# A change to a kernel

A Trainium2 kernel in raw Bass. Each change is traced through the code before it is run; then its result is given, and at the end why.

## The inputs

From the reference program:

~~~python
kernel_name = 'mk_adaln_attn_ffn_d2_seqx_r8_f7a60d'
~~~

The reference program's inputs, by name, type and shape:

~~~text
x: float32 [8, 256, 128]
condB_zX: float32 [8]
condB_zY: float32 [8]
condB_zR: float32 [8]
itok_B_0_7: int32 [8]
itok_B_0_2: int32 [8]
L0_attn_in_proj_w: float32 [4, 512, 128]
L0_attn_conv_w: float32 [4, 256, 4]
L0_attn_conv_b: float32 [4, 256]
L0_attn_x_proj_w: float32 [4, 40, 256]
L0_attn_dt_proj_w: float32 [4, 256, 8]
L0_attn_dt_proj_b: float32 [4, 256]
L0_attn_A_log: float32 [4, 256, 16]
L0_attn_D_skip: float32 [4, 256]
L0_attn_out_proj_w: float32 [4, 128, 256]
L0_attn_ln_g: float32 [128]
L0_attn_ln_b: float32 [128]
L0_cond2_W1: float32 [128, 512]
L0_cond2_b1: float32 [512]
L0_cond2_W2: float32 [512, 96]
L0_cond2_b2: float32 [96]
L0_cond2_We: float32 [8, 512, 32]
L0_cond2_be: float32 [8, 32]
L0_ffn_gate_kernel: float32 [128, 8]
L0_ffn_w0: float32 [8, 128, 512]
L0_ffn_w1: float32 [8, 128, 512]
L0_ffn_wo: float32 [8, 512, 128]
L1_cond_W1: float32 [128, 32]
L1_cond_b1: float32 [32]
L1_cond_v: float32 [32]
L1_attn_w_kv_down: float32 [128, 128]
L1_attn_w_kv_up: float32 [128, 2048]
L1_attn_w_q: float32 [128, 1024]
L1_attn_w_out: float32 [1024, 128]
L1_cond2_weight: float32 [8, 128, 128]
L1_cond2_bias: float32 [8, 128]
L1_ffn_w1: float32 [512, 128]
L1_ffn_w2: float32 [128, 512]
~~~

## The kernel

This version passes the check below. Parts that the changes do not touch are left out, as marked.

~~~python
from contextlib import ExitStack
import concourse.bass as bass
from concourse import mybir
F32 = mybir.dt.float32
BF16 = mybir.dt.bfloat16
I32 = mybir.dt.int32
U32 = mybir.dt.uint32
ALU = mybir.AluOpType
ACT = mybir.ActivationFunctionType
AX_X = mybir.AxisListType.X
P = 128
B, S, D = 8, 256, 128
TOK = B * S
NT = TOK // P
HALVES = 2
NS = 16
RANK = 8
TAPS = 4
LAYERS = 4
PAIR = 2 * S
NPAIR = B // 2
SLOTS = LAYERS * NPAIR
LN_EPS = 1e-5
BIG = 1.0e30
FF = 512
FC = FF // P
NE = 8
MC = 96
NH, HS = 16, 64
HD = NH * HS
SCALE = HS ** -0.5
TRI = 3 * P
ROUND = 1.5 * 2 ** 23
RT, RT_DIFF = 18, 12
XPN = 3 * 2 * NS + RANK
BC3 = 3 * 2 * NS
FC_TAP = 0
FC_Z = TAPS * 2 * P
FC_XP = FC_Z + 2 * P
FC_DTB = FC_XP + HALVES * XPN
FC_CB = FC_DTB + HALVES
FC_END = FC_CB + HALVES
SC_D = 0
SC_OUT = HALVES * P
SC_END = SC_OUT + HALVES * P
def wait(eng, sem, value):
    if isinstance(value, int) and value <= 0:
        return
    eng.wait_ge(sem, value)
def program(nc, io, stop_after=None):
    with ExitStack() as ctx:
        def sb(name, shape, dt=F32):
            return ctx.enter_context(nc.sbuf_tensor(name, shape, dt))
        def pb(name, shape, dt=F32):
            return ctx.enter_context(nc.psum_tensor(name, shape, dt))
        sems = {}
        def sem(name):
            if name not in sems:
                sems[name] = ctx.enter_context(nc.semaphore(name))
            return sems[name]
# ... lines 61 to 63 left out
        ps_Y = banks[:, 5, :].rearrange("p (a l) -> p a l", a=2)
        ps_F = [banks[:, 6 + i, :] for i in range(2)]
        ident = sb("ident", [P, P])
        mean_w = sb("mean_w", [P, P])
        ypad = sb("ypad", [P, B, S + 2])
        xs = sb("xs", [P, TOK])
        zb = sb("zb", [P, 3, B])
        lng = sb("lng", [P, 1])
# ... lines 72 to 77 left out
        wF = sb("wF", [P, FC_END])
        wS = sb("wS", [P, SC_END])
# ... lines 80 to 82 left out
        xm = [sb(f"xm{i}", [P, HALVES, PAIR]) for i in range(2)]
# ... lines 84 to 86 left out
        bc = [sb(f"bc{i}", [BC3, PAIR], BF16) for i in range(2)]
        xc = sb("xc", [P, PAIR])
        rstd = sb("rstd", [P, PAIR])
        xn = sb("xn", [P, 2, S + TAPS - 1])
        xh = sb("xh", [P, HALVES, PAIR])
# ... lines 92 to 99 left out
        dt8 = rstd[BC3:BC3 + RANK, :]
# ... lines 101 to 109 left out
        scrF = nc.dram_tensor("scrF", [LAYERS, P, FC_END], F32).ap()
        scrS = nc.dram_tensor("scrS", [LAYERS, P, SC_END], F32).ap()
        out_tok = io["out"].rearrange("b (c p) f -> p (b c) f", p=P)
        x_tok = io["x"].rearrange("b (c p) f -> p (b c) f", p=P)
        def layer_of(ap, L):
            return ap[bass.ds(L, 1)].rearrange("l p n -> (l p) n")
        a_h0, a_h1, a_h2, a_h3, a_dA0, a_dA1, a_Cb0, a_Cb1 = (
            t[:, :, :].rearrange("p a b -> p (a b)") for t in (*h, *dA, *Cb))
        def carve(area, *widths):
            at, got = 0, []
            for w in widths:
                got.append(area[:, at:at + w])
                at += w
            assert at <= area.shape[1], (at, area.shape)
            return got
        def fold(ap, a):
            return ap.rearrange("p (a b) -> p a b", a=a)
# ... lines 127 to 152 left out
        V = fold(V_, 2)
        qT, kT = (fold(t, 8) for t in carve(a_h2, 8 * S, 8 * S))
        Pr = carve(a_h3, *[TRI] * 4)
        PT = carve(a_dA0, *[TRI] * 4)
        sums, inv, negm = (t.rearrange("p (a b) -> p a b", a=2) for t in (ssum, sinv, smx))
# ... lines 158 to 178 left out
        def bank(k, n=512):
            return banks[:, k, 0:n]
        DONE_R = ("res", SLOTS + NPAIR)
        class Chain:
            def __init__(self, e, name, base=0):
                self.e, self.name, self.base, self.k = e, name, base, 0
            def __call__(self, ins):
                self.k += 1
                ins.then_inc(sem(self.name), 1)
            def sync(self):
                self.e.wait_ge(sem(self.name), self.base + self.k)
        def tail_sync(e):
            e.wait_ge(sem(DONE_R[0]), DONE_R[1])
            def dma(dst, src, name):
                e.dma_start(dst, src).then_inc(sem(name), 16)
# ... lines 194 to 211 left out
            def expert(x, k):
                a0, a1, ao = ex[k]
                dma(a0, layer_of(io["L0_ffn_w0"], x), f"ex{k}")
                dma(a1, layer_of(io["L0_ffn_w1"], x), f"ex{k}")
                dma(ao, io["L0_ffn_wo"][bass.ds(x, 1)].rearrange("a (c p) o -> p (a c) o", p=P), f"ex{k}")
# ... lines 217 to 238 left out
            def conditioned(b, q):
                sid = e.value_load(ids[0:1, bass.ds(b, 1)], min_val=0, max_val=NE - 1)
                e.wait_ge(sem("f_c"), b + 7)
                dma(fcw[q], layer_of(io["cw"], sid), f"cw{q}")
                dma(fcb[q], bass.AP(io["L1_cond2_bias"].tensor, sid * P, [[0, P], [1, P]]), f"cw{q}")
            def result(b, q):
                e.wait_ge(sem("f_o"), 2 * b + 6)
                dma(out_tok[:, bass.ds(b * 2, 2), :], fo[q], "out")
# ... lines 247 to 268 left out
        def tail_tensor(e):
# ... lines 270 to 283 left out
            def up(b, q):
                wait(e, sem("gelu"), 4 * b - 4)
                for c in range(FC):
                    m = e.matmul(fold(banks[:, 2 * q + c // 2, :], 2)[:, c % 2, :], mW1[:, c * P:(c + 1) * P],
                                 xs[:, bass.ds(b * S, S)], start=True, stop=True)
                m.then_inc(sem("up"), 1)
            def down(b, j, q):
                e.wait_ge(sem("gelu"), 4 * b + 4)
                e.wait_ge(sem(f"we{q}"), 32 * j + 32)
                e.wait_ge(sem("rT"), b + 7)
                for c in range(FC):
                    m = e.matmul(bank(4 + q, S), mWcat[q][:, c, :], mH[q][:, c, :], start=(c == 0), stop=(c == 3))
                m.then_inc(sem("dn"), 1)
# ... lines 297 to 312 left out
            def ex_up(G, g, k):
                for c in range(FC):
                    X = G * 4 + c
                    wait(e, sem("mo_int"), X - 1)
                    for w in range(2):
                        m = e.matmul(bank(2 * (c % 2) + w), ex[k][w][:, c * P:(c + 1) * P],
                                     rT[:, g * 512:(g + 1) * 512], start=True, stop=True)
                    m.then_inc(sem("mo_up"), 1)
            def ex_down(G, g, k):
                e.wait_ge(sem("mo_int"), 4 * G + 4)
                wait(e, sem("mo_acc"), 4 * G - 4)
                for j in range(4):
                    for c in range(FC):
                        m = e.matmul(bank(6 + g % 2)[:, j * P:(j + 1) * P], inter[g % 2][:, c, j * P:(j + 1) * P],
                                     ex[k][2][:, c, :], start=(c == 0), stop=(c == 3))
                m.then_inc(sem("mo_dn"), 1)
            def ex_body(j, first):
                for k in range(2):
                    e.wait_ge(sem(f"ex{k}"), 48 * j + 48)
                    for g in range(4):
                        G = j * 8 + k * 4 + g
                        ex_up(G, g, k)
                        if not (first and k == 0 and g == 0):
                            ex_down(G - 1, (g - 1) % 4, k if g else 1 - k)
# ... lines 337 to 376 left out
            def qk_bank(dst, w, rhs, c):
                for i in range(2):
                    m = e.matmul(fold(banks[:, dst, :], 2)[:, i, :], w[:, (c + i) * P:(c + i + 1) * P], rhs,
                                 start=True, stop=True)
                return m
            def scores(b, hp):
                wait(e, sem("P"), (16 * b + 2 * hp - 2) if hp >= 2 else 0)
# ... lines 384 to 393 left out
            def turn(b, hd):
                e.wait_ge(sem("P"), 16 * b + hd + 1)
                if hd >= 2:
                    e.wait_ge(sem("PT"), 16 * b + hd - 1)
                for k in range(3):
                    m = e.transpose(bank(4 + hd % 2)[:, k * P:(k + 1) * P], Pr[hd % 4][:, k * P:(k + 1) * P], ident[:])
                m.then_inc(sem("PT_ps"), 1)
            def values(b, hp):
                if hp == 4:
                    e.wait_ge(sem("att_y"), 4 * b + 2)
                for hd in (2 * hp, 2 * hp + 1):
                    e.wait_ge(sem("PT"), 16 * b + hd + 1)
                    c = (hd % 8) * HS
                    pt, v = PT[hd % 4], hd * HS
                    e.matmul(bank(6)[:, c:c + HS], pt[:, 0:P], V[:, 0, v:v + HS], start=True, stop=True)
                    e.matmul(bank(7)[:, c:c + HS], pt[:, P:2 * P], V[:, 0, v:v + HS], start=True, stop=False)
                    m = e.matmul(bank(7)[:, c:c + HS], pt[:, 2 * P:3 * P], V[:, 1, v:v + HS], start=False, stop=True)
                m.then_inc(sem("av"), 1)
# ... lines 412 to 493 left out
        def tail_scalar(e):
# ... lines 495 to 505 left out
            def gelu(b, q):
                e.wait_ge(sem("up"), b + 1)
                wait(e, sem("dn"), b - 1)
                for c in range(FC):
                    e.activation(mH[q][:, c, :], fold(banks[:, 2 * q + c // 2, :], 2)[:, c % 2, :], ACT.Gelu,
                                 bias=mB1[:, c:c + 1]).then_inc(sem("gelu"), 1)
# ... lines 512 to 519 left out
            def silu(G, first):
                for c in range(FC):
                    X = G * 4 + c
                    e.wait_ge(sem("mo_up"), X + 1)
                    if not (first and c < 2):
                        e.wait_ge(sem("mo_int"), X - 1)
                    e.activation(sil[c % 2], bank(2 * (c % 2)), ACT.Silu).then_inc(sem("mo_sil"), 1)
# ... lines 527 to 571 left out
                        m.then_inc(sem("P"), 1)
# ... lines 573 to 583 left out
        def tail_vector(e):
# ... lines 585 to 608 left out
            def each(ap):
                return ap.unsqueeze(2).to_broadcast([P, NT, NE])
            iota = io_.unsqueeze(1).to_broadcast([P, NT, NE])
            def top(m, oh):
                r(e.tensor_reduce(m, lg, AX_X, ALU.max)); r.sync()
                r(e.tensor_tensor(tmp, lg, each(m), ALU.is_equal)); r.sync()
                r(e.scalar_tensor_tensor(out=tmp, in0=tmp, scalar=-100.0, in1=iota, op0=ALU.mult, op1=ALU.add)); r.sync()
                r(e.tensor_reduce(i1, tmp, AX_X, ALU.min)); r.sync()
                r(e.tensor_tensor(oh, tmp, each(i1), ALU.is_equal)); r.sync()
# ... lines 618 to 633 left out
            def ex_mul(G, g):
                for c in range(FC):
                    e.wait_ge(sem("mo_sil"), G * 4 + c + 1)
                    e.tensor_tensor(inter[g % 2][:, c, :], sil[c % 2], bank(2 * (c % 2) + 1), ALU.mult
                                    ).then_inc(sem("mo_int"), 1)
            def ex_acc(G, g, x):
                e.wait_ge(sem("mo_dn"), G + 1)
                for j in range(4):
                    t = 4 * g + j
                    e.scalar_tensor_tensor(out=xt[:, t, :], in0=bank(6 + g % 2)[:, j * P:(j + 1) * P],
                                           scalar=oh1[:, t, bass.ds(x, 1)], in1=xt[:, t, :], op0=ALU.mult, op1=ALU.add
                                           ).then_inc(sem("mo_acc"), 1)
            def ex_body(j, first):
                for k in range(2):
                    for g in range(4):
                        G = j * 8 + k * 4 + g
                        ex_mul(G, g)
                        if not (first and k == 0 and g == 0):
                            ex_acc(G - 1, (g - 1) % 4, j * 2 + k - (0 if g else 1))
# ... lines 653 to 703 left out
                def maxima(hp):
                    e.wait_ge(sem("S2_ps"), 8 * b + hp + 1)
                    lo = 2 * (hp % 2)
                    for jc in range(2):
                        c0, n = (0, P) if jc == 0 else (P, 2 * P)
                        m = e.tensor_reduce(smx2[:, jc, 2 * hp:2 * hp + 2], banks[:, lo:lo + 2, c0:c0 + n], AX_X, ALU.max)
                        m.then_inc(sem("smax"), 1)
                    e.wait_ge(sem("smax"), 16 * b + 2 * hp + 2)
                    e.tensor_scalar(negm[:, :, 2 * hp:2 * hp + 2], smx2[:, :, 2 * hp:2 * hp + 2], -SCALE, None, ALU.mult
                                    ).then_inc(sem("negm"), 1)
                def turned(hd):
                    e.wait_ge(sem("PT_ps"), 16 * b + hd + 1)
                    if hd >= 4:
                        e.wait_ge(sem("av"), 8 * b + hd // 2 - 1)
                    e.tensor_copy(PT[hd % 4], bank(4 + hd % 2, TRI)).then_inc(sem("PT"), 1)
                def finish(half):
                    e.wait_ge(sem("av"), 8 * b + 4 * half + 4)
                    hs = slice(8 * half, 8 * half + 8)
                    e.reciprocal(inv[:, :, hs], sums[:, :, hs]).then_inc(sem("inv"), 1)
                    e.wait_ge(sem("inv"), 2 * b + half + 1)
                    for jc in range(2):
                        e.tensor_tensor(y[:, jc, half * 512:(half + 1) * 512].rearrange("p (h d) -> p h d", h=8),
                                        bank(6 + jc).rearrange("p (h d) -> p h d", h=8),
                                        inv[:, jc, hs].unsqueeze(2).to_broadcast([P, 8, HS]), ALU.mult
                                        ).then_inc(sem("att_y"), 1)
# ... lines 729 to 759 left out
            def quantise(m, src, tmp_t, dst, row):
                m(e.tensor_reduce(fr[:, 2, :], src, AX_X, ALU.max, apply_absolute_value=True)); m.sync()
                m(e.tensor_scalar(fr[:, 2, :], fr[:, 2, :], LN_EPS, None, ALU.max)); m.sync()
                m(e.reciprocal(fr[:, 3, :], fr[:, 2, :]))
                m(e.tensor_scalar(fr[:, row, :], fr[:, 2, :], fsm[:, 14 + (row != 1):15 + (row != 1)], None, ALU.mult)); m.sync()
                m(e.tensor_scalar(fr[:, 3, :], fr[:, 3, :], 127.0, None, ALU.mult)); m.sync()
                for t in range(2):
                    m(e.tensor_scalar(tmp_t[:, t, :], src[:, t, :], fr[:, 3, t:t + 1], ROUND, ALU.mult, ALU.add))
                m.sync()
                m(e.tensor_scalar(tmp_t, tmp_t, -ROUND, 127.0, ALU.add, ALU.min)); m.sync()
                e.tensor_scalar(dst, tmp_t, -128.0, None, ALU.max).then_inc(sem("f_q" if row == 1 else "f_q2"), 1)
# ... lines 771 to 793 left out
        def _(e):
# ... lines 795 to 800 left out
            def prepare(L):
                e.wait_ge(sem("scr"), 32 * L + 32)
                e.dma_start(raw_in, layer_of(io["in_w"], L)).then_inc(sem("raw"), 16)
                e.dma_start(raw_cw, bass.AP(io["conv_w"].tensor, L * (TAPS * 2 * P), [[0, P], [1, TAPS * 2 * P]])
                            ).then_inc(sem("raw"), 16)
                e.dma_start(bunF[:, FC_Z:FC_CB], layer_of(io["zxp_w"], L)).then_inc(sem("raw"), 16)
                e.dma_start(raw_out, layer_of(io["out_w"], L)).then_inc(sem("raw"), 16)
                e.dma_start(raw_sm, layer_of(io["small"], L)).then_inc(sem("raw"), 16)
                e.wait_ge(sem("bun"), 5 * L + 5)
                e.dma_start(layer_of(scrF, L), bunF).then_inc(sem("scr"), 16)
                e.dma_start(layer_of(scrS, L), bunS).then_inc(sem("scr"), 16)
            def load(L):
                wait(e, sem("dt"), L * (2 * NPAIR))
                wait(e, sem("dt_ps"), L * (2 * NPAIR))
                e.dma_start(wF[:], layer_of(scrF, L)).then_inc(sem("wF"), 16)
                e.dma_start(wdt[BC3:BC3 + RANK, :], layer_of(io["dt_w"], L)).then_inc(sem("wF"), 16)
                wait(e, sem("o_ps"), L * NPAIR)
                e.dma_start(wS[:], layer_of(scrS, L)).then_inc(sem("wS"), 16)
            e.sem_inc(sem("scr"), 32)
            with e.Fori(0, LAYERS) as L:
# ... lines 821 to 827 left out
        def _(e):
            count = [0]
            def const(ins):
                count[0] += 1
                ins.then_inc(sem("const"), 1)
                e.wait_ge(sem("const"), count[0])
            def diagonal(t, value, base, cols):
                const(e.affine_select(out=t, in_=t, compare_op=ALU.not_equal, fill=value, base=base,
                                      pattern=cols, channel_multiplier=1))
# ... lines 837 to 842 left out
            diagonal(tri[:, 0:1], 2.0, -1, [[0, 1]])
            diagonal(tri[:, P - 1:P], 2.0, 2 - P, [[0, 1]])
            const(e.memset(mean_w[:], 1.0 / P))
            const(e.memset(eps[:], LN_EPS))
            const(e.memset(xn[:, :, 0:TAPS - 1], 0.0))
            for part in range(3):
                if part == 0:
# ... lines 850 to 854 left out
            def slot(p, q):
                for i in range(2):
                    n = 2 * p + i
                    for half in range(HALVES):
                        hb = h[2 * i + half]
                        e.wait_ge(sem("scan"), 2 * n + half + 1)
                        e.wait_ge(sem("C"), 8 * n + 8)
                        e.tensor_tensor(hb[:], hb[:], Cb[i][:], ALU.mult).then_inc(sem("hC"), 1)
            with e.Fori(0, SLOTS) as p:
                slot(p, 0)
            tail_gpsimd(e)
        def cols(t):
            c = (t % NPAIR) * PAIR
            return bass.ds(c, PAIR)
        def pe_mean(e, t, q):
            e.wait_ge(sem("res"), t + 1)
            wait(e, sem("dt"), 2 * t)
            e.matmul(ps_F[0][:], mean_w[:], xs[:, cols(t)], start=True, stop=True).then_inc(sem("mean"), 1)
        def dve_center(e, t, q):
            e.wait_ge(sem("mean"), t + 1)
            e.tensor_tensor(xc[:], xs[:, cols(t)], ps_F[0][:], ALU.subtract).then_inc(sem("xc"), 1)
        def act_square(e, t, q):
            e.wait_ge(sem("xc"), t + 1)
            e.activation(rstd[:], xc[:], ACT.Square).then_inc(sem("sq"), 1)
        def pe_var(e, t, q):
            e.wait_ge(sem("sq"), t + 1)
            e.matmul(ps_F[1][:], mean_w[:], rstd[:], start=True, stop=True).then_inc(sem("var"), 1)
        def act_rstd(e, t, q):
            e.wait_ge(sem("var"), t + 1)
            e.activation(rstd[:], ps_F[1][:], ACT.Ln, bias=eps[:, 0:1]).then_inc(sem("lnv"), 1)
            e.wait_ge(sem("lnv"), t + 1)
            e.activation(rstd[:], rstd[:], ACT.Exp, scale=-0.5).then_inc(sem("rstd"), 1)
        def dve_norm(e, t, q):
            e.wait_ge(sem("rstd"), t + 1)
            e.scalar_tensor_tensor(out=xc[:], in0=xc[:], scalar=lng[:, 0:1], in1=rstd[:],
                                   op0=ALU.mult, op1=ALU.mult).then_inc(sem("xg"), 1)
            e.wait_ge(sem("xg"), t + 1)
            e.tensor_scalar(xn[:, :, TAPS - 1:], xc[:].rearrange("p (b l) -> p b l", b=2), lnb[:, 0:1], None,
                            ALU.add).then_inc(sem("xn"), 1)
        def pe_conv(e, t, q):
            e.wait_ge(sem("xn"), t + 1)
            e.wait_ge(sem("wF"), 32 * (t // NPAIR) + 32)
            for half in range(HALVES):
                for k in range(TAPS):
                    m = e.matmul(ps_F[half][:].rearrange("p (b l) -> p b l", b=2),
                                 wF[:, FC_TAP + k * 2 * P + half * P:FC_TAP + k * 2 * P + (half + 1) * P],
                                 xn[:, :, k:k + S], start=(k == 0), stop=(k == TAPS - 1))
                m.then_inc(sem("conv"), 1)
        def dve_xh(e, t, q):
            for half in range(HALVES):
                e.wait_ge(sem("conv"), 2 * t + half + 1)
                e.tensor_scalar(xh[:, half, :], ps_F[half][:], wF[:, FC_CB + half:FC_CB + half + 1], None,
                                ALU.add).then_inc(sem("xh"), 1)
        def act_th(e, t, q):
            e.wait_ge(sem("xh"), 2 * t + 2)
            e.activation(th[:], xh[:], ACT.Tanh).then_inc(sem("th"), 1)
        def dve_xm(e, t, q):
            e.wait_ge(sem("th"), t + 1)
            e.scalar_tensor_tensor(out=xm[q][:], in0=th[:], scalar=1.0, in1=xh[:],
                                   op0=ALU.add, op1=ALU.mult).then_inc(sem("xm"), 1)
        def pe_z(e, t, q):
            for half in range(HALVES):
                e.wait_ge(sem("xh"), 2 * t + half + 1)
                c = FC_Z + half * P
                e.matmul(ps_F[half][:].rearrange("p (b l) -> p b l", b=2), wF[:, c:c + P],
                         xn[:, :, TAPS - 1:], start=True, stop=True).then_inc(sem("z_ps"), 1)
        def act_zt(e, t, q):
            e.wait_ge(sem("xm"), t + 1)
            for half in range(HALVES):
                e.wait_ge(sem("z_ps"), 2 * t + half + 1)
                e.activation(th[:, half, :], ps_F[half][:], ACT.Tanh, scale=0.5).then_inc(sem("zt"), 1)
        def dve_zs(e, t, q):
            for half in range(HALVES):
                e.wait_ge(sem("zt"), 2 * t + half + 1)
                e.scalar_tensor_tensor(out=zs[q][:, half, :], in0=th[:, half, :], scalar=1.0,
                                       in1=ps_F[half][:], op0=ALU.add, op1=ALU.mult).then_inc(sem("zs"), 1)
        def pe_xproj(e, t, q):
            e.wait_ge(sem("zs"), 2 * t + 1)
            e.wait_ge(sem("xm"), t + 1)
            for half in range(HALVES):
                c = FC_XP + half * XPN
                m = e.matmul(ps_F[0][0:XPN, :], wF[:, c:c + XPN], xm[q][:, half, :],
                             start=(half == 0), stop=(half == 1))
            m.then_inc(sem("xd"), 1)
        def dve_split(e, t, q):
            e.wait_ge(sem("xd"), t + 1)
            m = 2 * NS
            e.tensor_copy(bc[q][:, :], ps_F[0][0:BC3, :]).then_inc(sem("split"), 1)
            e.tensor_copy(dt8, ps_F[0][BC3:XPN, :]).then_inc(sem("split"), 1)
            e.wait_ge(sem("split"), 5 * t + 1)
            e.tensor_tensor(r1, ps_F[0][0:BC3, :], bc[q][:, :], ALU.subtract).then_inc(sem("split"), 1)
            e.wait_ge(sem("split"), 5 * t + 3)
            e.tensor_copy(r2[2 * m:BC3, :], r1[2 * m:BC3, :]).then_inc(sem("split"), 1)
            e.tensor_copy(bc[q][m:2 * m, :], r1[m:2 * m, :]).then_inc(sem("split"), 1)
            e.wait_ge(sem("split"), 5 * t + 4)
            e.tensor_tensor(bc[q][2 * m:BC3, :], r1[2 * m:BC3, :], r2[2 * m:BC3, :],
                            ALU.subtract).then_inc(sem("bc"), 1)
        def pe_dt(e, t, q):
            for half in range(HALVES):
                if half == 0:
                    e.wait_ge(sem("split"), 5 * t + 2)
                    e.wait_ge(sem("zs"), 2 * t + 2)
                    e.wait_ge(sem("res"), t - 1 + NPAIR)
                else:
                    e.wait_ge(sem("bc"), t + 1)
                e.matmul(ps_F[1 - half][:], wdt[BC3:BC3 + RANK, half * P:(half + 1) * P], dt8,
                         start=True, stop=True).then_inc(sem("dt_ps"), 1)
        def dve_amin(e, t, q):
            for half in range(HALVES):
                e.wait_ge(sem("dt_ps"), 2 * t + half + 1)
                e.tensor_scalar(xh[:, half, :], ps_F[1 - half][:], wF[:, FC_DTB + half:FC_DTB + half + 1], 40.0,
                                ALU.add, ALU.min).then_inc(sem("amin"), 1)
        def act_softplus(e, t, q):
            e.wait_ge(sem("amin"), 2 * t + 2)
            e.activation(xh[:], xh[:], ACT.Exp).then_inc(sem("sp"), 1)
            e.wait_ge(sem("sp"), 2 * t + 1)
            e.activation(xh[:], xh[:], ACT.Ln, bias=1.0).then_inc(sem("sp"), 1)
        def dve_dt(e, t, q):
            e.wait_ge(sem("sp"), 2 * t + 2)
            for half in range(HALVES):
                e.scalar_tensor_tensor(out=dt[:, half, :], in0=ps_F[1 - half][:],
                                       scalar=wF[:, FC_DTB + half:FC_DTB + half + 1], in1=xh[:, half, :],
                                       op0=ALU.add, op1=ALU.max).then_inc(sem("dt"), 1)
            e.wait_ge(sem("dt"), 2 * t + 2)
            e.tensor_tensor(u[:], dt[:], xm[q][:], ALU.mult).then_inc(sem("u"), 1)
        def pe_B(e, p, q, i):
            n = 2 * p + i
            if i == 0:
                e.wait_ge(sem("bc"), p + 1)
            for g in range(4):
                wait(e, sem("mul"), 8 * n + 2 * g - 2)
                for j in range(4):
                    m = e.matmul(ps_B[g % 2][:, j, :], sel[:, 4 * g + j, :], bc[q][:, i * S:(i + 1) * S],
                                 start=True, stop=True)
                m.then_inc(sem("B"), 1)
        def pe_C(e, p, q, i, lo, hi):
            n = 2 * p + i
            for c in range(lo, hi):
                wait(e, sem("C"), 8 * n + c)
                for j in range(2):
                    m = e.matmul(ps_C[:, j, :], sel[:, NS + 2 * c + j, :], bc[q][:, i * S:(i + 1) * S],
                                 start=True, stop=True)
                m.then_inc(sem("C_ps"), 1)
        def act_C(e, p, q, i, lo, hi):
            n = 2 * p + i
            wait(e, sem("hC"), 2 * n - 2)
            for c in range(lo, hi):
                e.wait_ge(sem("C_ps"), 8 * n + c + 1)
                e.activation(Cb[i][:, 2 * c:2 * c + 2, :], ps_C, ACT.Copy).then_inc(sem("C"), 1)
        def act_dA(e, p, q, i, half):
            n = 2 * p + i
            if i == 0 and half == 0:
                wait(e, sem("dA"), 4 * p)
                e.activation(A_cur[q][:], A_all[:, bass.ds(p // NPAIR, 1), :].rearrange("p l s -> p (l s)"),
                             ACT.Copy).then_inc(sem("A_cur"), 1)
                e.wait_ge(sem("A_cur"), p + 1)
                e.wait_ge(sem("dt"), 2 * p + 2)
            wait(e, sem("scan"), 2 * n + half - 1)
            if isinstance(p, int) and p == 0:
                e.wait_ge(sem("dA0"), 2)
            for s in range(NS):
                m = e.activation(dA[half][:, s, 1:S], dt[:, half, i * S + 1:(i + 1) * S], ACT.Exp,
                                 scale=A_cur[q][:, half * NS + s:half * NS + s + 1])
            m.then_inc(sem("dA"), 1)
        def dve_mul(e, p, q, i, g):
            n = 2 * p + i
            e.wait_ge(sem("B"), 4 * n + g + 1)
            if g == 0:
                e.wait_ge(sem("u"), p + 1)
                if isinstance(p, int) and p == 0:
                    e.wait_ge(sem("scr"), 32 * LAYERS + 32)
            for half in range(HALVES):
                e.tensor_tensor(h[2 * i + half][:, 4 * g:4 * g + 4, :], ps_B[g % 2],
                                u[:, half, i * S:(i + 1) * S].unsqueeze(1).to_broadcast([P, 4, S]),
                                ALU.mult).then_inc(sem("mul"), 1)
        def dve_scan(e, p, q, i, half):
            n = 2 * p + i
            e.wait_ge(sem("dA"), 2 * n + half + 1)
            e.wait_ge(sem("mul"), 8 * n + 8)
            hb = h[2 * i + half][:, :, :].rearrange("p s l -> p (s l)")
            e.tensor_tensor_scan(hb, dA[half][:, :, :].rearrange("p s l -> p (s l)"), hb, 0.0,
                                 ALU.mult, ALU.add).then_inc(sem("scan"), 1)
        def pe_sum(e, p, q, i, half):
            n = 2 * p + i
            e.wait_ge(sem("hC"), 2 * n + half + 1)
            if half == 0:
                wait(e, sem("gate"), n)
            if i == 0 and half == 0:
                e.wait_ge(sem("wS"), 16 * (p // NPAIR) + 16)
            for s in range(NS):
                e.matmul(ps_Y[:, half, :], ident[:], h[2 * i + half][:, s, :], start=(s == 0), stop=False)
            e.matmul(ps_Y[:, half, :], wS[:, SC_D + half * P:SC_D + (half + 1) * P],
                     xm[q][:, half, i * S:(i + 1) * S], start=False, stop=True).then_inc(sem("y"), 1)
        def dve_gate(e, p, q, i):
            n = 2 * p + i
            e.wait_ge(sem("y"), 2 * n + 2)
            e.tensor_tensor(yz[:, :, i, :], ps_Y, zs[q][:, :, i * S:(i + 1) * S],
                            ALU.mult).then_inc(sem("gate"), 1)
        def pe_out(e, p, q):
            e.wait_ge(sem("gate"), 2 * p + 2)
            if isinstance(p, int) and p >= SLOTS - 2:
                e.wait_ge(sem("dt"), 2 * SLOTS)
                wait(e, sem("res"), p + NPAIR)
            else:
                e.wait_ge(sem("zs"), 2 * p + 6)
            for half in range(HALVES):
                m = e.matmul(ps_F[1][:], wS[:, SC_OUT + half * P:SC_OUT + (half + 1) * P],
                             yz[:, half, :, :].rearrange("p i l -> p (i l)"), start=(half == 0), stop=(half == 1))
            m.then_inc(sem("o_ps"), 1)
        def dve_res(e, p, q):
            e.wait_ge(sem("o_ps"), p + 1)
            e.tensor_tensor(xs[:, cols(p)], xs[:, cols(p)], ps_F[1][:], ALU.add).then_inc(sem("res"), 1)
            e.wait_ge(sem("res"), p + 1 + NPAIR)
        def pe_slot(e, p, q, prev, nxt):
            r = 1 - q
            for i in range(2):
                if nxt and i == 0:
                    pe_mean(e, p + 1, r)
                pe_B(e, p, q, i)
                if i == 0:
                    if nxt:
                        pe_var(e, p + 1, r)
                    pe_C(e, p, q, i, 0, 8)
                    if nxt:
                        pe_conv(e, p + 1, r)
                    if prev:
                        pe_sum(e, p - 1, r, 1, 0)
                    if nxt:
                        pe_z(e, p + 1, r)
                    if prev:
                        pe_sum(e, p - 1, r, 1, 1)
                else:
                    if prev:
                        pe_out(e, p - 1, r)
                    if nxt:
                        pe_xproj(e, p + 1, r)
                    pe_C(e, p, q, i, 0, 8)
                    if nxt:
                        pe_dt(e, p + 1, r)
                    pe_sum(e, p, q, 0, 0)
                    pe_sum(e, p, q, 0, 1)
        def act_slot(e, p, q, prev, nxt):
            r = 1 - q
            for i in range(2):
                if nxt and i == 1:
                    act_zt(e, p + 1, r)
                act_dA(e, p, q, i, 0)
                if nxt and i == 0:
                    act_square(e, p + 1, r)
                act_C(e, p, q, i, 0, 4)
                if nxt and i == 0:
                    act_rstd(e, p + 1, r)
                act_dA(e, p, q, i, 1)
                act_C(e, p, q, i, 4, 8)
                if nxt and i == 0:
                    act_th(e, p + 1, r)
                if nxt and i == 1:
                    act_softplus(e, p + 1, r)
        def dve_slot(e, p, q, prev, nxt):
            r = 1 - q
            for i in range(2):
                dve_mul(e, p, q, i, 0)
                if nxt:
                    (dve_center, dve_zs)[i](e, p + 1, r)
                dve_mul(e, p, q, i, 1)
                dve_mul(e, p, q, i, 2)
                if i == 1 and nxt:
                    dve_split(e, p + 1, r)
                dve_mul(e, p, q, i, 3)
                if i == 0 and nxt:
                    dve_norm(e, p + 1, r)
                if i == 1 and prev:
                    dve_res(e, p - 1, r)
                dve_scan(e, p, q, i, 0)
                if nxt:
                    (dve_xh, dve_amin)[i](e, p + 1, r)
                dve_scan(e, p, q, i, 1)
                if i == 0:
                    if prev:
                        dve_gate(e, p - 1, r, 1)
                    if nxt:
                        dve_xm(e, p + 1, r)
                else:
                    dve_gate(e, p, q, 0)
                    if nxt:
                        dve_dt(e, p + 1, r)
        def slots(e, slot):
            slot(e, 0, 0, False, True)
            with e.Fori(0, (SLOTS - 2) // 2) as j:
                slot(e, j * 2 + 1, 1, True, True)
                slot(e, j * 2 + 2, 0, True, True)
            slot(e, SLOTS - 1, 1, True, False)
        LAST, LQ = SLOTS - 1, 1
        @block.tensor
        def _(e):
            e.wait_ge(sem("x_in"), 16)
            e.wait_ge(sem("const"), CONSTS)
            for k in range(4):
                wait(e, sem("xT"), k - 1)
                for j in range(4):
                    m = e.transpose(ps_F[k % 2][:, j * P:(j + 1) * P], xtok[:, 4 * k + j, :], ident[:])
                m.then_inc(sem("xT_ps"), 1)
            for k in range(4):
                e.wait_ge(sem("xT"), 4 if k < 2 else 4)
                wait(e, sem("lapx"), k - 1)
                e.matmul(ps_F[k % 2][:].rearrange("p (b l) -> p b l", b=2), tri,
                         ypad[:, 2 * k:2 * k + 2, 1:S + 1], start=True, stop=True).then_inc(sem("lapx_ps"), 1)
            pe_mean(e, 0, 0)
            pe_var(e, 0, 0)
            pe_conv(e, 0, 0)
            pe_z(e, 0, 0)
            pe_xproj(e, 0, 0)
            pe_dt(e, 0, 0)
            slots(e, pe_slot)
            pe_sum(e, LAST, LQ, 1, 0)
            pe_sum(e, LAST, LQ, 1, 1)
            pe_out(e, LAST, LQ)
            tail_tensor(e)
        @block.scalar
        def _(e):
            for k in range(4):
                e.wait_ge(sem("xT_ps"), k + 1)
                e.activation(ypad[:, 2 * k:2 * k + 2, 1:S + 1], ps_F[k % 2][:].rearrange("p (b l) -> p b l", b=2),
                             ACT.Copy).then_inc(sem("xT"), 1)
            for k in range(4):
                e.wait_ge(sem("lapx_ps"), k + 1)
                e.activation(lapx[:, 2 * k:2 * k + 2, :], ps_F[k % 2][:].rearrange("p (b l) -> p b l", b=2),
                             ACT.Copy).then_inc(sem("lapx"), 1)
            e.wait_ge(sem("alog_in"), 16)
            e.activation(A_all[:], A_all[:], ACT.Exp).then_inc(sem("A"), 1)
            e.wait_ge(sem("A"), 1)
            e.activation(A_all[:], A_all[:], ACT.Copy, scale=-1.0).then_inc(sem("A"), 1)
            e.wait_ge(sem("A"), 2)
            act_square(e, 0, 0)
            act_rstd(e, 0, 0)
            act_th(e, 0, 0)
            act_zt(e, 0, 0)
            act_softplus(e, 0, 0)
            slots(e, act_slot)
            tail_scalar(e)
        @block.vector
        def _(e):
            y = ypad[:, :, 1:S + 1]
            count = [0]
            def du(ins):
                count[0] += 1
                ins.then_inc(sem("du"), 1)
                e.wait_ge(sem("du"), count[0])
            def per_batch(j):
                return zb[:, j, :].unsqueeze(2).to_broadcast([P, B, S])
# ... lines 1205 to 1219 left out
            e.sem_inc(sem("res"), NPAIR)
            e.wait_ge(sem("const"), CONSTS)
            with e.Fori(0, LAYERS) as L:
                e.wait_ge(sem("raw"), 80 * L + 80)
# ... lines 1224 to 1229 left out
                for half in range(HALVES):
                    e.tensor_scalar(bunS[:, SC_D + half * P:SC_D + (half + 1) * P], ident[:],
                                    raw_sm[:, HALVES + half:HALVES + half + 1], None, ALU.mult
                                    ).then_inc(sem("bun"), 1)
                e.tensor_scalar(bunS[:, SC_OUT:SC_END], raw_out, 0.5, None, ALU.mult).then_inc(sem("bun"), 1)
            e.wait_ge(sem("ln_in"), 32)
            dve_center(e, 0, 0)
            dve_norm(e, 0, 0)
            dve_xh(e, 0, 0)
            dve_xm(e, 0, 0)
            dve_zs(e, 0, 0)
            dve_split(e, 0, 0)
# ... lines 1242 to 1244 left out
            dve_gate(e, LAST, LQ, 1)
            dve_res(e, LAST, LQ)
            tail_vector(e)
CONSTS = 15
def laid_out(a):
    import numpy as np
    def halves_first(w):
        n = w.shape[2]
        return w.reshape(LAYERS, HALVES, P, n).transpose(0, 2, 1, 3).reshape(LAYERS, P, HALVES * n)
    in_t = a["L0_attn_in_proj_w"].transpose(0, 2, 1)
    xp = a["L0_attn_x_proj_w"].transpose(0, 2, 1)
    xp = np.concatenate([xp[:, :, RANK:]] * 3 + [xp[:, :, :RANK]], axis=2)
    col = lambda n: a[n].reshape(LAYERS, HALVES, P).transpose(0, 2, 1)
    return {
        "in_w": in_t[:, :, :2 * P],
        "conv_w": a["L0_attn_conv_w"].transpose(0, 2, 1),
        "zxp_w": np.concatenate([in_t[:, :, 2 * P:], halves_first(xp), col("L0_attn_dt_proj_b")], axis=2),
        "out_w": halves_first(a["L0_attn_out_proj_w"].transpose(0, 2, 1)),
        "small": np.concatenate([col("L0_attn_conv_b"), col("L0_attn_D_skip")], axis=2),
        "dt_w": a["L0_attn_dt_proj_w"].transpose(0, 2, 1),
        "b1c": a["L0_cond2_b1"].reshape(FC, P).T,
        "cw": a["L1_cond2_weight"].transpose(0, 2, 1),
        "f1t": a["L1_ffn_w1"].T,
        "f2t": a["L1_ffn_w2"].T.reshape(FC, P, P).transpose(1, 0, 2).reshape(P, FF),
        "A_log": a["L0_attn_A_log"].reshape(LAYERS, HALVES, P, NS).transpose(2, 0, 1, 3).reshape(P, -1),
    }
def constants():
    import numpy as np
    j, l = np.arange(S)[:, None], np.arange(S)[None, :]
    keep = np.stack([l <= j, l >= j, l != j])
    by_part = keep.reshape(3, 2, P, S).transpose(2, 0, 1, 3)
    return {
        "iota8": (100 + np.arange(NE)).astype(np.float32),
        "pmask": np.where(by_part, 0, -BIG).astype(np.float32).reshape(P, -1),
        "pcnt": by_part.sum(-1).astype(np.float32).reshape(P, -1),
        "cmask": np.where(np.arange(P)[None, :] <= np.arange(P)[:, None], 0, -BIG).astype(np.float32),
    }
SAME = ["x", "condB_zX", "condB_zY", "condB_zR", "itok_B_0_7", "itok_B_0_2", "L0_attn_ln_g", "L0_attn_ln_b",
# ... lines 1283 to 1285 left out
def kernel(**inputs):
# ... lines 1287 to 1292 left out
    io = {n: nc.dram_tensor(f"in_{n}", v.shape, mybir.dt.from_np(v.dtype), kind="ExternalInput").ap()
          for n, v in arrays.items()}
    io["out"] = nc.dram_tensor("out_x", (B, S, D), F32, kind="ExternalOutput").ap()
# ... lines 1296 to 1299 left out
~~~

## The check

Each version is built for the chip and then run in the instruction-level simulator with its race detector on. The run must end, and the outputs must be finite and agree with the reference within bounds. A version can fail by a data race, a semaphore race, a deadlock, NaN or inf, wrong values, a read of memory that it has not written, or a refusal by the build. The simulator fills memory that was never written with NaN and refuses most reads of bytes that still belong to an earlier tile.

## Change 1, to the kernel above

~~~diff
--- before.py
+++ after.py
@@ -65,6 +65,7 @@
         ps_F = [banks[:, 6 + i, :] for i in range(2)]
         ident = sb("ident", [P, P])
         mean_w = sb("mean_w", [P, P])
+        center_w = sb("center_w", [P, P])
         ypad = sb("ypad", [P, B, S + 2])
         xs = sb("xs", [P, TOK])
         zb = sb("zb", [P, 3, B])
@@ -843,6 +844,7 @@
             diagonal(tri[:, 0:1], 2.0, -1, [[0, 1]])
             diagonal(tri[:, P - 1:P], 2.0, 2 - P, [[0, 1]])
             const(e.memset(mean_w[:], 1.0 / P))
+            const(e.tensor_tensor(center_w[:], ident[:], mean_w[:], ALU.subtract))
             const(e.memset(eps[:], LN_EPS))
             const(e.memset(xn[:, :, 0:TAPS - 1], 0.0))
             for part in range(3):
@@ -866,16 +868,13 @@
         def cols(t):
             c = (t % NPAIR) * PAIR
             return bass.ds(c, PAIR)
-        def pe_mean(e, t, q):
+        def pe_center(e, t, q):
             e.wait_ge(sem("res"), t + 1)
             wait(e, sem("dt"), 2 * t)
-            e.matmul(ps_F[0][:], mean_w[:], xs[:, cols(t)], start=True, stop=True).then_inc(sem("mean"), 1)
-        def dve_center(e, t, q):
-            e.wait_ge(sem("mean"), t + 1)
-            e.tensor_tensor(xc[:], xs[:, cols(t)], ps_F[0][:], ALU.subtract).then_inc(sem("xc"), 1)
+            e.matmul(ps_F[0][:], center_w[:], xs[:, cols(t)], start=True, stop=True).then_inc(sem("cen"), 1)
         def act_square(e, t, q):
-            e.wait_ge(sem("xc"), t + 1)
-            e.activation(rstd[:], xc[:], ACT.Square).then_inc(sem("sq"), 1)
+            e.wait_ge(sem("cen"), t + 1)
+            e.activation(rstd[:], ps_F[0][:], ACT.Square).then_inc(sem("sq"), 1)
         def pe_var(e, t, q):
             e.wait_ge(sem("sq"), t + 1)
             e.matmul(ps_F[1][:], mean_w[:], rstd[:], start=True, stop=True).then_inc(sem("var"), 1)
@@ -886,7 +885,7 @@
             e.activation(rstd[:], rstd[:], ACT.Exp, scale=-0.5).then_inc(sem("rstd"), 1)
         def dve_norm(e, t, q):
             e.wait_ge(sem("rstd"), t + 1)
-            e.scalar_tensor_tensor(out=xc[:], in0=xc[:], scalar=lng[:, 0:1], in1=rstd[:],
+            e.scalar_tensor_tensor(out=xc[:], in0=ps_F[0][:], scalar=lng[:, 0:1], in1=rstd[:],
                                    op0=ALU.mult, op1=ALU.mult).then_inc(sem("xg"), 1)
             e.wait_ge(sem("xg"), t + 1)
             e.tensor_scalar(xn[:, :, TAPS - 1:], xc[:].rearrange("p (b l) -> p b l", b=2), lnb[:, 0:1], None,
@@ -900,12 +899,11 @@
                                  wF[:, FC_TAP + k * 2 * P + half * P:FC_TAP + k * 2 * P + (half + 1) * P],
                                  xn[:, :, k:k + S], start=(k == 0), stop=(k == TAPS - 1))
                 m.then_inc(sem("conv"), 1)
-        def dve_xh(e, t, q):
+        def act_th(e, t, q):
             for half in range(HALVES):
                 e.wait_ge(sem("conv"), 2 * t + half + 1)
-                e.tensor_scalar(xh[:, half, :], ps_F[half][:], wF[:, FC_CB + half:FC_CB + half + 1], None,
-                                ALU.add).then_inc(sem("xh"), 1)
-        def act_th(e, t, q):
+                e.activation(xh[:, half, :], ps_F[half][:], ACT.Identity, bias=wF[:, FC_CB + half:FC_CB + half + 1]
+                             ).then_inc(sem("xh"), 1)
             e.wait_ge(sem("xh"), 2 * t + 2)
             e.activation(th[:], xh[:], ACT.Tanh).then_inc(sem("th"), 1)
         def dve_xm(e, t, q):
@@ -936,23 +934,24 @@
                 m = e.matmul(ps_F[0][0:XPN, :], wF[:, c:c + XPN], xm[q][:, half, :],
                              start=(half == 0), stop=(half == 1))
             m.then_inc(sem("xd"), 1)
+        def act_round(e, t, q):
+            e.wait_ge(sem("xd"), t + 1)
+            e.activation(bc[q][:, :], ps_F[0][0:BC3, :], ACT.Copy).then_inc(sem("hi"), 1)
+            e.activation(dt8, ps_F[0][BC3:XPN, :], ACT.Copy).then_inc(sem("hi"), 1)
         def dve_split(e, t, q):
-            e.wait_ge(sem("xd"), t + 1)
+            e.wait_ge(sem("hi"), 2 * t + 1)
             m = 2 * NS
-            e.tensor_copy(bc[q][:, :], ps_F[0][0:BC3, :]).then_inc(sem("split"), 1)
-            e.tensor_copy(dt8, ps_F[0][BC3:XPN, :]).then_inc(sem("split"), 1)
-            e.wait_ge(sem("split"), 5 * t + 1)
             e.tensor_tensor(r1, ps_F[0][0:BC3, :], bc[q][:, :], ALU.subtract).then_inc(sem("split"), 1)
-            e.wait_ge(sem("split"), 5 * t + 3)
+            e.wait_ge(sem("split"), 3 * t + 1)
             e.tensor_copy(r2[2 * m:BC3, :], r1[2 * m:BC3, :]).then_inc(sem("split"), 1)
             e.tensor_copy(bc[q][m:2 * m, :], r1[m:2 * m, :]).then_inc(sem("split"), 1)
-            e.wait_ge(sem("split"), 5 * t + 4)
+            e.wait_ge(sem("split"), 3 * t + 2)
             e.tensor_tensor(bc[q][2 * m:BC3, :], r1[2 * m:BC3, :], r2[2 * m:BC3, :],
                             ALU.subtract).then_inc(sem("bc"), 1)
         def pe_dt(e, t, q):
             for half in range(HALVES):
                 if half == 0:
-                    e.wait_ge(sem("split"), 5 * t + 2)
+                    e.wait_ge(sem("hi"), 2 * t + 2)
                     e.wait_ge(sem("zs"), 2 * t + 2)
                     e.wait_ge(sem("res"), t - 1 + NPAIR)
                 else:
@@ -977,11 +976,11 @@
                                        op0=ALU.add, op1=ALU.max).then_inc(sem("dt"), 1)
             e.wait_ge(sem("dt"), 2 * t + 2)
             e.tensor_tensor(u[:], dt[:], xm[q][:], ALU.mult).then_inc(sem("u"), 1)
-        def pe_B(e, p, q, i):
+        def pe_B(e, p, q, i, lo, hi):
             n = 2 * p + i
-            if i == 0:
+            if i == 0 and lo == 0:
                 e.wait_ge(sem("bc"), p + 1)
-            for g in range(4):
+            for g in range(lo, hi):
                 wait(e, sem("mul"), 8 * n + 2 * g - 2)
                 for j in range(4):
                     m = e.matmul(ps_B[g % 2][:, j, :], sel[:, 4 * g + j, :], bc[q][:, i * S:(i + 1) * S],
@@ -1034,17 +1033,19 @@
             hb = h[2 * i + half][:, :, :].rearrange("p s l -> p (s l)")
             e.tensor_tensor_scan(hb, dA[half][:, :, :].rearrange("p s l -> p (s l)"), hb, 0.0,
                                  ALU.mult, ALU.add).then_inc(sem("scan"), 1)
-        def pe_sum(e, p, q, i, half):
+        def pe_sum(e, p, q, i, half, part):
             n = 2 * p + i
-            e.wait_ge(sem("hC"), 2 * n + half + 1)
-            if half == 0:
-                wait(e, sem("gate"), n)
-            if i == 0 and half == 0:
-                e.wait_ge(sem("wS"), 16 * (p // NPAIR) + 16)
-            for s in range(NS):
+            if part == 0:
+                e.wait_ge(sem("hC"), 2 * n + half + 1)
+                if half == 0:
+                    wait(e, sem("gate"), n)
+            for s in range(4 * part, 4 * part + 4):
                 e.matmul(ps_Y[:, half, :], ident[:], h[2 * i + half][:, s, :], start=(s == 0), stop=False)
-            e.matmul(ps_Y[:, half, :], wS[:, SC_D + half * P:SC_D + (half + 1) * P],
-                     xm[q][:, half, i * S:(i + 1) * S], start=False, stop=True).then_inc(sem("y"), 1)
+            if part == 3:
+                if i == 0 and half == 0:
+                    e.wait_ge(sem("wS"), 16 * (p // NPAIR) + 16)
+                e.matmul(ps_Y[:, half, :], wS[:, SC_D + half * P:SC_D + (half + 1) * P],
+                         xm[q][:, half, i * S:(i + 1) * S], start=False, stop=True).then_inc(sem("y"), 1)
         def dve_gate(e, p, q, i):
             n = 2 * p + i
             e.wait_ge(sem("y"), 2 * n + 2)
@@ -1067,77 +1068,99 @@
             e.wait_ge(sem("res"), p + 1 + NPAIR)
         def pe_slot(e, p, q, prev, nxt):
             r = 1 - q
-            for i in range(2):
-                if nxt and i == 0:
-                    pe_mean(e, p + 1, r)
-                pe_B(e, p, q, i)
-                if i == 0:
-                    if nxt:
-                        pe_var(e, p + 1, r)
-                    pe_C(e, p, q, i, 0, 8)
-                    if nxt:
-                        pe_conv(e, p + 1, r)
-                    if prev:
-                        pe_sum(e, p - 1, r, 1, 0)
-                    if nxt:
-                        pe_z(e, p + 1, r)
-                    if prev:
-                        pe_sum(e, p - 1, r, 1, 1)
-                else:
-                    if prev:
-                        pe_out(e, p - 1, r)
-                    if nxt:
-                        pe_xproj(e, p + 1, r)
-                    pe_C(e, p, q, i, 0, 8)
-                    if nxt:
-                        pe_dt(e, p + 1, r)
-                    pe_sum(e, p, q, 0, 0)
-                    pe_sum(e, p, q, 0, 1)
+            def sums(i, half, part):
+                if i == 1:
+                    pe_sum(e, p, q, 0, half, part)
+                elif prev:
+                    pe_sum(e, p - 1, r, 1, half, part)
+            def front(f):
+                if nxt:
+                    f(e, p + 1, r)
+            pe_C(e, p, q, 0, 0, 1)
+            front(pe_center)
+            sums(0, 0, 0)
+            pe_C(e, p, q, 0, 1, 2)
+            sums(0, 0, 1)
+            pe_B(e, p, q, 0, 2, 3)
+            pe_C(e, p, q, 0, 2, 3)
+            front(pe_var)
+            sums(0, 0, 2)
+            pe_B(e, p, q, 0, 3, 4)
+            pe_C(e, p, q, 0, 3, 4)
+            sums(0, 0, 3)
+            for part in range(4):
+                pe_C(e, p, q, 0, 4 + part, 5 + part)
+                sums(0, 1, part)
+            pe_B(e, p, q, 1, 0, 2)
+            front(pe_conv)
+            pe_C(e, p, q, 1, 0, 1)
+            sums(1, 0, 0)
+            pe_C(e, p, q, 1, 1, 2)
+            front(pe_z)
+            sums(1, 0, 1)
+            pe_B(e, p, q, 1, 2, 3)
+            pe_C(e, p, q, 1, 2, 3)
+            sums(1, 0, 2)
+            pe_B(e, p, q, 1, 3, 4)
+            front(pe_xproj)
+            pe_C(e, p, q, 1, 3, 4)
+            sums(1, 0, 3)
+            if prev:
+                pe_out(e, p - 1, r)
+            pe_C(e, p, q, 1, 4, 5)
+            sums(1, 1, 0)
+            front(pe_dt)
+            for part in range(1, 4):
+                pe_C(e, p, q, 1, 4 + part, 5 + part)
+                sums(1, 1, part)
+            if nxt:
+                pe_B(e, p + 1, r, 0, 0, 2)
         def act_slot(e, p, q, prev, nxt):
             r = 1 - q
-            for i in range(2):
-                if nxt and i == 1:
-                    act_zt(e, p + 1, r)
-                act_dA(e, p, q, i, 0)
-                if nxt and i == 0:
-                    act_square(e, p + 1, r)
-                act_C(e, p, q, i, 0, 4)
-                if nxt and i == 0:
-                    act_rstd(e, p + 1, r)
-                act_dA(e, p, q, i, 1)
-                act_C(e, p, q, i, 4, 8)
-                if nxt and i == 0:
-                    act_th(e, p + 1, r)
-                if nxt and i == 1:
-                    act_softplus(e, p + 1, r)
+            def front(f):
+                if nxt:
+                    f(e, p + 1, r)
+            act_dA(e, p, q, 0, 0)
+            act_C(e, p, q, 0, 0, 2)
+            front(act_square)
+            act_C(e, p, q, 0, 2, 8)
+            act_dA(e, p, q, 0, 1)
+            front(act_rstd)
+            act_dA(e, p, q, 1, 0)
+            front(act_th)
+            act_C(e, p, q, 1, 0, 2)
+            front(act_zt)
+            act_C(e, p, q, 1, 2, 4)
+            front(act_round)
+            act_C(e, p, q, 1, 4, 8)
+            act_dA(e, p, q, 1, 1)
+            front(act_softplus)
         def dve_slot(e, p, q, prev, nxt):
             r = 1 - q
-            for i in range(2):
-                dve_mul(e, p, q, i, 0)
+            def front(f):
                 if nxt:
-                    (dve_center, dve_zs)[i](e, p + 1, r)
-                dve_mul(e, p, q, i, 1)
-                dve_mul(e, p, q, i, 2)
-                if i == 1 and nxt:
-                    dve_split(e, p + 1, r)
-                dve_mul(e, p, q, i, 3)
-                if i == 0 and nxt:
-                    dve_norm(e, p + 1, r)
-                if i == 1 and prev:
-                    dve_res(e, p - 1, r)
-                dve_scan(e, p, q, i, 0)
-                if nxt:
-                    (dve_xh, dve_amin)[i](e, p + 1, r)
-                dve_scan(e, p, q, i, 1)
-                if i == 0:
-                    if prev:
-                        dve_gate(e, p - 1, r, 1)
-                    if nxt:
-                        dve_xm(e, p + 1, r)
-                else:
-                    dve_gate(e, p, q, 0)
-                    if nxt:
-                        dve_dt(e, p + 1, r)
+                    f(e, p + 1, r)
+            for g in range(4):
+                dve_mul(e, p, q, 0, g)
+            dve_scan(e, p, q, 0, 0)
+            if prev:
+                dve_gate(e, p - 1, r, 1)
+            dve_scan(e, p, q, 0, 1)
+            front(dve_norm)
+            dve_mul(e, p, q, 1, 0)
+            dve_mul(e, p, q, 1, 1)
+            front(dve_xm)
+            dve_mul(e, p, q, 1, 2)
+            front(dve_zs)
+            dve_mul(e, p, q, 1, 3)
+            front(dve_split)
+            if prev:
+                dve_res(e, p - 1, r)
+            dve_scan(e, p, q, 1, 0)
+            front(dve_amin)
+            dve_scan(e, p, q, 1, 1)
+            dve_gate(e, p, q, 0)
+            front(dve_dt)
         def slots(e, slot):
             slot(e, 0, 0, False, True)
             with e.Fori(0, (SLOTS - 2) // 2) as j:
@@ -1159,15 +1182,17 @@
                 wait(e, sem("lapx"), k - 1)
                 e.matmul(ps_F[k % 2][:].rearrange("p (b l) -> p b l", b=2), tri,
                          ypad[:, 2 * k:2 * k + 2, 1:S + 1], start=True, stop=True).then_inc(sem("lapx_ps"), 1)
-            pe_mean(e, 0, 0)
+            pe_center(e, 0, 0)
             pe_var(e, 0, 0)
             pe_conv(e, 0, 0)
             pe_z(e, 0, 0)
             pe_xproj(e, 0, 0)
             pe_dt(e, 0, 0)
+            pe_B(e, 0, 0, 0, 0, 2)
             slots(e, pe_slot)
-            pe_sum(e, LAST, LQ, 1, 0)
-            pe_sum(e, LAST, LQ, 1, 1)
+            for half in range(HALVES):
+                for part in range(4):
+                    pe_sum(e, LAST, LQ, 1, half, part)
             pe_out(e, LAST, LQ)
             tail_tensor(e)
         @block.scalar
@@ -1189,6 +1214,7 @@
             act_rstd(e, 0, 0)
             act_th(e, 0, 0)
             act_zt(e, 0, 0)
+            act_round(e, 0, 0)
             act_softplus(e, 0, 0)
             slots(e, act_slot)
             tail_scalar(e)
@@ -1233,9 +1259,7 @@
                                     ).then_inc(sem("bun"), 1)
                 e.tensor_scalar(bunS[:, SC_OUT:SC_END], raw_out, 0.5, None, ALU.mult).then_inc(sem("bun"), 1)
             e.wait_ge(sem("ln_in"), 32)
-            dve_center(e, 0, 0)
             dve_norm(e, 0, 0)
-            dve_xh(e, 0, 0)
             dve_xm(e, 0, 0)
             dve_zs(e, 0, 0)
             dve_split(e, 0, 0)
@@ -1245,7 +1269,7 @@
             dve_gate(e, LAST, LQ, 1)
             dve_res(e, LAST, LQ)
             tail_vector(e)
-CONSTS = 15
+CONSTS = 16
 def laid_out(a):
     import numpy as np
     def halves_first(w):
~~~

### Trace

1. The diff in order.
- New SBUF `center_w` [128,128] F32, 512 B per partition; one more GPSIMD `const`, `ident - mean_w`; `CONSTS` 15 to 16.
- `pe_mean` and `dve_center` become `pe_center` into `ps_F[0]` (bank 6), semaphore `cen`; `act_square` and `dve_norm` read bank 6.
- `dve_xh` moves into `act_th` (ACT, Identity plus bias, semaphore `xh`).
- `act_round` writes `bc[q]` and `dt8` on ACT, semaphore `hi`; `split` drops from 5 to 3 per t.
- `pe_B` gets a range; `pe_sum` gets `part` 0..3, with the `wS` wait moved to part 3.
- The three slot functions are reordered; `pe_B(p+1)` groups 0,1 are issued one slot early; prologue and epilogue follow.

2. Constants. `ident` and `mean_w` are written by earlier `const` calls, each followed by `e.wait_ge(sem("const"), count[0])`. Inputs and output are SBUF, legal for GPSIMD. One added increment matches 15 to 16. The total SBUF use cannot be formed.

3. Bank 6 during the norm. Can anything overwrite the centred values before `dve_norm` reads them? `pe_var` writes bank 7; `pe_conv` waits `xn` t+1, which follows the read into `xc`. Before it, `pe_center` waits `dt` 2t, so `dve_dt` of t-1 has read bank 6. Closed.

4. `xh` changes writer. Its last users at t-1 are `dve_dt` and `dve_amin`/softplus. `act_th` waits `conv`, which follows `cen`, and `pe_center` waited `dt` 2t. `pe_z` overwrites `ps_F[half]` only after `xh` 2t+half+1. Closed.

5. `act_round` beside `dve_split`. DVE starts on `hi` 2t+1 while ACT may still read `ps_F[0][BC3:XPN]`. Do they collide in bank 6? ACT reads partitions 96-103, quadrant 3; DVE reads 0-95, quadrants 0-2. The Trainium skill's PSUM page says two engines may use different quadrants of a bank at once. `pe_dt` half 0 waits `hi` 2t+2 and half 1 waits `bc`, so bank 6 is rewritten after both. No collision.

6. `split` counts. Per t: r1 gives 3t+1, r2 gives 3t+2, the `bc` copy 3t+3. The waits 3t+1 and 3t+2 match the producers of r1 and r2. The definitions of `r1` and `r2` are left out. The old `bc[r]` readers are earlier matmuls, ahead of `xd`; the Trainium skill's TensorE page says matmuls complete in program order.

7. Early `pe_B(p+1)`, n=2p+2. Group 0 waits `mul` 8n-2, the third pair of n-1; group 1 waits 8n. Both come from DVE in slot p. `bc` p+2 comes from `dve_split(p+1)` in slot p. The h buffers were last read by `sums(1,*,*)`, issued before these matmuls. Closed.

8. Slot 0. PE: C(0), center of 1, C(1), B2 and so on. ACT: dA(0,0), C 0..2, square, C 2..8. DVE: mul 0..3, scan(0,0), scan(0,1), norm. `pe_var` needs `sq`, and ACT reaches it after two C groups that PE has issued. `pe_conv` needs `xn`, after scan(0,1), whose dA(0,1) needs no later PE work. `pe_xproj` needs `zs` 3; that needs zt, z_ps and mul(1,2), all fed by work issued before xproj. `sums(1,0,3)` has p=0 and waits `wS` 16*0+16=16; `load(0)` supplies it with `o_ps` 0. Slot 0 passes.

9. Slot 1, p=1. `sums(0,0,0)` is `pe_sum(0,...,1,0,0)`, n=1: `hC` 3 and `gate` 1, both produced from slot 0 work. `dve_gate(0,1)` waits `y` 4, given by `sums(0,1,3)`. ACT C 2..8 runs before dA(0,1), so the C groups between the sums progress. `pe_out(0)` waits `zs` 6, the second zs of t=2, available. `dve_res(0)` waits `o_ps` 1; PE reaches `pe_out` after `sums(1,0,3)`, whose `wS` target is still 16. The slot completes, as do p=2 and p=3.

10. Layer boundary, p=4, NPAIR=4. Does the moved `wS` wait still come after the last use of the old weights? The loader does:
`wait(e, sem("o_ps"), L * NPAIR)`
`e.dma_start(wS[:], layer_of(scrS, L)).then_inc(sem("wS"), 16)`
For L=1 it needs `o_ps` 4. `pe_out(k)` raises `o_ps` to k+1, so 4 comes from `pe_out(3)`. In slot 4 that is `pe_out(e, p - 1, r)`.
The PE order in slot 4 is: `front(pe_xproj)`, `pe_C(e, p, q, 1, 3, 4)`, `sums(1, 0, 3)`, then `if prev: pe_out(e, p - 1, r)`.
`sums(1,0,3)` is `pe_sum(e, 4, q, 0, 0, 3)`: part 3, i 0, half 0, hence `e.wait_ge(sem("wS"), 16 * (4 // 4) + 16)` = 32. `wS` stands at 16 from load(0).
So PE waits for `wS` 32, the sync queue waits for `o_ps` 4, and `pe_out(3)` sits behind PE's wait. That is a cycle.

11. Can another line break it? `o_ps` is raised only in `pe_out`; slot 3 issued `pe_out(2)`, giving 3. Before the change, `pe_out(p-1)` preceded `pe_sum(p,0,0)` in the i=1 half, so the order was load-compatible. The sync lines that call `load` are partly left out, but the printed body of `load` ties the second `wS` increment to `o_ps` 4. An early load would also overwrite the `SC_OUT` columns that `pe_out(3)` still has to read.

12. Can PE reach that wait in slot 4? The `wF` wait of `pe_conv(t=4)` falls in slot 3: 64, from load(1), which waits `dt` 8 and `dt_ps` 8. Those are given by t=3 in slot 2. The `wF` DMA is issued before the `o_ps` wait, so it passes. In slot 4 the `front` pieces use t=5 and also pass, so PE arrives and stops. DVE then waits in `dve_res(3)` for `o_ps` 4.

13. Weighing. The new PSUM reads, the `xh` and `bc` handovers and the early B groups close. The slot 4 cycle does not depend on timing: it is met in the first middle trip that crosses a layer, before any output. No printed line gives an earlier race or a build refusal. The forecast is a deadlock between the tensor queue at `wS` 32 and the sync queue at `o_ps` 4.

Verdict before the run: it deadlocks (chance of passing: 3 in 100).

### Result

The version deadlocked.

~~~text
DeadlockException: Deadlock detected!
simulate(): machine quiescent with 10 timeline(s) still parked — deadlock:
  Core 0: PE waits for SP, SP waits for PE.
  The program has branches, so an instruction said to be still to come may never run.
  Core 0: PE is stuck at I-1315 (Matmult, kernel.py:1047): wS (Sem111) is 16 and must be >= 32. SP I-138 (DMACopy, kernel.py:819) would add 16, but comes 1 instruction after I-5587, where SP is stuck.
  Core 0: SP is stuck at I-5587 (FusedRegOps, just before kernel.py:819): o_ps (Sem110) is 3 and must be >= 4. PE I-1046 (Matmult, kernel.py:1062) adds 1 on each pass of its loop, and PE is stuck in that loop at I-1315; 3 more instructions would add to it.
  Core 0: DVE is stuck at I-5708 (FusedRegOps, just before kernel.py:1067): o_ps (Sem110) is 3 and must be >= 4. PE I-1046 (Matmult, kernel.py:1062) adds 1 on each pass of its loop, and PE is stuck in that loop at I-1315; 3 more instructions would add to it.
  Core 0: ACT is stuck at I-3413 (Activation, kernel.py:1002): C_ps (Sem158) is 76 and must be >= 77. PE I-823 (Matmult, kernel.py:994) adds 1 on each pass of its loop, and PE is stuck in that loop at I-1315; 47 more instructions would add to it.
  Core 0: PL is stuck at I-5620 (FusedRegOps, just before kernel.py:864): scan (Sem133) is 18 and must be >= 19. DVE I-4060 (TensorScalarPtr, kernel.py:1034) adds 1 on each pass of its loop, and DVE is stuck in that loop at I-5708; 11 more instructions would add to it
~~~

## Trying a fix

Step 10 found it. PE at line 1047 needs `wS` 32 and has 16; SP has `o_ps` 3 and needs 4; the missing `pe_out(3)` stands behind PE's wait. It must be issued before `sums(1, 0, 3)`, still after the old layer's sums.

~~~diff
--- before.py
+++ after.py
@@ -1105,7 +1105,7 @@
             front(pe_xproj)
             pe_C(e, p, q, 1, 3, 4)
-            sums(1, 0, 3)
             if prev:
                 pe_out(e, p - 1, r)
+            sums(1, 0, 3)
             pe_C(e, p, q, 1, 4, 5)
             sums(1, 1, 0)
~~~

In slot 4 `pe_out(3)` now raises `o_ps` to 4 before PE asks for `wS` 32, and slots 8 and 12 follow. Its `gate` and `zs` waits rest on work already issued, and `zs` frees bank 7. Old `SC_D` reads precede it. No count or allocation changes. The remaining risk is an alias in the left-out `r1` and `r2` definitions, or a tail fault that the deadlock hid. Chance of passing: 87 in 100.

The patched version passed the check.

The run confirms that every layer crossing completes and that the values agree; the patched version was not run on a chip. The patch cures the fault: both waits stay, and `pe_out` of the previous slot is issued one place earlier, with no wait added. It gives up only the place of `sums(1, 0, 3)` ahead of `pe_out`. The check also found no fault in the tail or from the left-out definitions of `r1` and `r2`, which the deadlock could have hidden; those definitions remain unprinted.

## Why change 1 failed

The rule comes from the code: the single `wS` buffer is refilled for layer L only after `wait(e, sem("o_ps"), L * NPAIR)`, because `pe_out` reads its `SC_OUT` columns. So the last `pe_out` of the old layer has to precede, on the PE queue, the first wait for the new weights. In the first kernel it did: `pe_out(e, p - 1, r)` ran before `pe_sum(e, p, q, 0, 0)`.

A chip would hang too (not run). The engines' queues are in order for these waits, and the Trainium skill's page on debugging hangs lists an unsatisfiable set of semaphore waits as a cause.

The trace in hindsight. The forecast of a deadlock was right, and steps 10 and 11 decided it; both hold. Step 2 rests on left-out lines for who writes `ident`. Step 6 leaves `r1` and `r2` open, as their definitions are not printed. Step 11 leaves open how `load` is called; the message settles this, since SP is stuck just before the DMA that would refill `wS`. The message also bears out step 12: PE reached slot 4 past the earlier waits. The trace named no second fault, and the patched version showed none.

To carry over. When a reorder moves a wait for reloaded weights relative to the last use of the old ones on the same queue, run the first trip that crosses a layer and check that the increment which releases the reload is issued before that wait.
